# Sparse-masked cosine attention with residual layer norm: five hand-synchronised engines, split-fp16 matmuls, a looped projection phase and a pipelined attention phase

A Trainium2 kernel in raw Bass, reviewed for correctness before it was run.

## The reference

~~~python
import numpy as np
import jax
import jax.numpy as jnp
def _softmax(x, axis=-1):
    return jax.nn.softmax(x, axis=axis)
def _gelu(x):
    return jax.nn.gelu(x, approximate=True)
def _silu(x):
    return jax.nn.silu(x)
def _sigmoid(x):
    return jax.nn.sigmoid(x)
def _layernorm(x, axis=-1, eps=1e-5):
    m = jnp.mean(x, axis=axis, keepdims=True)
    v = jnp.var(x, axis=axis, keepdims=True)
    return (x - m) / jnp.sqrt(v + eps)
def _scatter_add(tgt, idx, src, axis=0):
    return tgt.at[idx].add(src)
def _segment_sum(src, seg, n):
    return jax.ops.segment_sum(src, seg, n)
kernel_name = 'mk_adj_resnorm_d1_adj_256_a2fd0e'
def setup_inputs(seed: int = 0):
    np.random.seed(seed)
    _w = jnp.asarray
    def _rec_inputs():
        import jax
        import jax.numpy as jnp
        _gk = jax.random.key(seed)
        x = -0.0005207 + 1.001 * jax.random.normal(jax.random.fold_in(_gk, 1), (8192, 256), jnp.float32)
        _a = jax.random.bernoulli(jax.random.fold_in(_gk, 2), 0.000976562, (8192, 8192))
        _a = jnp.logical_or(_a, jnp.swapaxes(_a, -1, -2))
        _a = jnp.logical_or(_a, jnp.eye(8192, dtype=bool))
        adj = _a.astype(jnp.int32)
        return x, adj
    x, adj = _rec_inputs()
    def _L0_gnn_setup():
        import jax, jax.numpy as jnp
        import numpy as np
        N, D, H = (8192, 256, 128)
        KEEP_RATIO = 0.5
        TEMP = 1.0
        COS_EPS = 0.0001
        NEG = -9000000000000000.0
        def _cos_normalize(x):
            n = jnp.linalg.norm(x, axis=-1, keepdims=True)
            return x / jnp.maximum(n, COS_EPS)
        key = jax.random.key(seed)
        k1, k2, k3, k4 = jax.random.split(key, 4)
        features = jax.random.normal(k1, (N, D), dtype=jnp.float32)
        adj = jax.random.randint(k2, (N, N), 0, 2, dtype=jnp.int32)
        Wq = jax.random.normal(k3, (H, D), dtype=jnp.float32) * 0.001
        Wk = jax.random.normal(k4, (H, D), dtype=jnp.float32) * 0.001
        return {'features': features, 'adj': adj, 'Wq': Wq, 'Wk': Wk}
    _L0_gnn_all = _L0_gnn_setup()
    _L0_gnn_in = {k: v for k, v in _L0_gnn_all.items() if k in ('Wq', 'Wk', )}
    del _L0_gnn_all
    return {
        "x": x,
        "adj": adj,
        "L0_gnn_Wq": _L0_gnn_in["Wq"],
        "L0_gnn_Wk": _L0_gnn_in["Wk"],
    }
def reference(x, adj, L0_gnn_Wq, L0_gnn_Wk):
    import jax
    import jax.numpy as jnp
    def _L0_gnn_ref(features, adj, Wq, Wk):
        import jax, jax.numpy as jnp
        import numpy as np
        N, D, H = (8192, 256, 128)
        KEEP_RATIO = 0.5
        TEMP = 1.0
        COS_EPS = 0.0001
        NEG = -9000000000000000.0
        def _cos_normalize(x):
            n = jnp.linalg.norm(x, axis=-1, keepdims=True)
            return x / jnp.maximum(n, COS_EPS)
        Qn = _cos_normalize(features @ Wq.T)
        Kn = _cos_normalize(features @ Wk.T)
        raw_att = Kn @ Qn.T
        att = jnp.where(adj > 0, raw_att, NEG) * TEMP
        att = jax.nn.softmax(att, axis=1)
        prop_fea = att @ features
        adj_mask = (jnp.sum(adj, axis=1) > 0).astype(features.dtype)[:, None]
        prop_fea = adj_mask * prop_fea + (1.0 - adj_mask) * features
        return (1.0 - KEEP_RATIO) * prop_fea + KEEP_RATIO * features
    x = _layernorm(x + _L0_gnn_ref(x, adj, L0_gnn_Wq, L0_gnn_Wk), axis=-1)
    return x
_drawn_inputs = setup_inputs
def setup_inputs(seed=0):
    import zlib
    import numpy as np
    out = dict(_drawn_inputs(seed))
    spreads = {}
    factors = {}
    for name, (base, spread) in spreads.items():
        noise = np.random.default_rng([zlib.crc32(name.encode()), seed]).standard_normal(out[name].shape)
        drawn = base * np.exp(spread * noise) if base else spread * noise
        out[name] = jnp.asarray(drawn.astype(out[name].dtype))
    for name, factor in factors.items():
        out[name] = (out[name] * factor).astype(out[name].dtype)
    return out
~~~

## The kernel

A first version; none has passed the check yet.

The kernel projects x to normalised Q and K in fp32 and splits Q, K and x into high and low fp16 halves. K goes through a DRAM scratch tensor. It then runs 16 row blocks of 32 steps, with scores, exponential, packed adjacency mask and weighted sum pipelined over PE, ScalarE and VectorE. Row sums come from a ones column appended to x, and residual and layer norm are folded into the next block's steps. All ordering is by explicit semaphores with counts computed from the loop index.

~~~python
from contextlib import ExitStack
import concourse.bass as bass
from concourse import mybir
FP32, FP16 = mybir.dt.float32, mybir.dt.float16
INT32, INT8 = mybir.dt.int32, mybir.dt.int8
ALU, ACT, AX = mybir.AluOpType, mybir.ActivationFunctionType, mybir.AxisListType
def adjacency_attention(nc, x, adj, w_q, w_k, out):
    N, D = x.shape
    H = w_q.shape[0]
    P = 128
    QUADS, LANES = 4, 32
    TB = 4
    BLOCKS = N // (P * TB)
    ROWS = P * TB
    DH = D // P
    XW = D + 1
    STEP = 2
    STEPS = N // P // STEP
    CHUNK_STEPS = 4
    CHUNKS = STEPS // CHUNK_STEPS
    CW = N // QUADS // CHUNKS
    GROUPS = ROWS // LANES
    HALF = CW // 2
    TURN = 8
    LAG = 2
    EB = 4
    TOTAL = BLOCKS * STEPS
    SCALE = 16.0
    NORM_MIN_SQ = 1e-4 ** 2
    EPS = 1e-5
    LOAD = 16 * QUADS
    x_tiles = x.rearrange("(q b c t) d -> b q c (t d)", q=QUADS, b=BLOCKS, c=LANES, t=TB)
    out_tiles = out.rearrange("(q b c t) d -> b q c (t d)", q=QUADS, b=BLOCKS, c=LANES, t=TB)
    adj_tiles = adj.rearrange("(r b c t) (q x w) -> b x q c t r w",
                              r=QUADS, b=BLOCKS, c=LANES, t=TB, q=QUADS, x=CHUNKS, w=CW)
    k_store = nc.dram_tensor("k_split", (BLOCKS, P, 2 * ROWS), FP16, kind="Internal").ap()
    ctx = ExitStack()
    with ctx:
        def sb(name, shape, dt):
            return ctx.enter_context(nc.sbuf_tensor(name, shape, dt))
        def sem(name):
            return ctx.enter_context(nc.semaphore(name))
        xh = sb("xh", [P, N // P, XW], FP16)
        xl = sb("xl", [P, N // P, D], FP16)
        qh = sb("qh", [P, N], FP16)
        ql = sb("ql", [P, N], FP16)
        kk = sb("kk", [P, 2, 2 * ROWS], FP16)
        raw = [sb(f"raw{i}", [P, GROUPS, CW], INT32) for i in range(2)]
        packed = sb("packed", [P, 2, GROUPS, HALF], INT8)
        mask = sb("mask", [P, 2, ROWS, TB], INT8)
        ex = sb("ex", [P, EB, STEP * ROWS], FP32)
        ph = sb("ph", [P, EB, STEP * ROWS], FP16)
        pl = sb("pl", [P, EB, STEP * ROWS], FP16)
        acc_s = sb("acc_s", [P, TB, XW], FP32)
        x_row = sb("x_row", [P, TB, D], FP32)
        y = sb("y", [P, TB, D], FP32)
        ident = sb("ident", [P, P], FP32)
        minus_half = sb("minus_half", [P, 2 * TB], FP32)
        w_nat = sb("w_nat", [P, 2, D], FP32)
        w_t = sb("w_t", [P, DH, 2 * H], FP32)
        ss = sb("ss", [P, 2 * TB], FP32)
        ss_c = sb("ss_c", [P, 2 * TB], FP32)
        rn = sb("rn", [P, 2 * TB], FP32)
        half_m = sb("half_m", [P, TB], FP32)
        r_max = sb("r_max", [P, TB], FP32)
        r_inv = sb("r_inv", [P, TB], FP32)
        r_half = sb("r_half", [P, TB], FP32)
        x_fac = sb("x_fac", [P, TB], FP32)
        stats = sb("stats", [P, TB, 6], FP32)
        mv = sb("mv", [P, TB, 2], FP32)
        var_e = sb("var_e", [P, TB], FP32)
        rstd = sb("rstd", [P, TB], FP32)
        xs = [x_row, y]
        xt = ex[:, 0, :]
        sq = ex[:, 1, :]
        qkn = ex[:, 2, :]
        k_split = [ph[:, i, :] for i in range(2)]
        acc = ctx.enter_context(nc.psum_tensor("acc", [P, TB, 512], FP32))
        sc = ctx.enter_context(nc.psum_tensor("sc", [P, 2, STEP, ROWS], FP32))
        xt_p = acc[:, 0:2, :].rearrange("p a (t d) -> p (a t) d", d=D)
        qk_p = acc[:, 2:4, :].rearrange("p a (t h) -> p (a t) h", h=2 * H)
        w_loaded, w_tr, w_ready = sem("w_loaded"), sem("w_tr"), sem("w_ready")
        const_set, ident_set = sem("const_set"), sem("ident_set")
        xs_loaded = [sem("xs_loaded0"), sem("xs_loaded1")]
        x_transposed, xt_copied, projected = sem("x_transposed"), sem("xt_copied"), sem("projected")
        squared, summed, clamped, rn_ready = sem("squared"), sem("summed"), sem("clamped"), sem("rn_ready")
        normed, qk_transposed, split_hi, split_lo = sem("normed"), sem("qk_transposed"), sem("split_hi"), sem("split_lo")
        x_hi, x_lo = sem("x_hi"), sem("x_lo")
        k_stored = [sem("k_stored0"), sem("k_stored1")]
        adj_loaded = [sem("adj_loaded0"), sem("adj_loaded1")]
        k_loaded = [sem("k_loaded0"), sem("k_loaded1")]
        k_next = sem("k_next")
        FIN = 5 + 5 * TB
        adj_packed, mask_ready = sem("adj_packed"), sem("mask_ready")
        scores_ready, exp_done, masked = sem("scores_ready"), sem("exp_done"), sem("masked")
        hi_done, lo_done, av_done = sem("hi_done"), sem("lo_done"), sem("av_done")
        acc_ready, acc_copied = sem("acc_ready"), sem("acc_copied")
        x_loaded, fin, rstd_ready, y_done, stored = sem("x_loaded"), sem("fin"), sem("rstd_ready"), sem("y_done"), sem("stored")
        block = ctx.enter_context(nc.Block())
        def turns(eng, turn, last_apart=False):
            ends = STEPS - TURN if last_apart else STEPS
            turn(0, 0)
            with_loop(eng, TURN, STEPS, TURN, lambda m: turn(0, m))
            def whole(i):
                turn(i, 0)
                with_loop(eng, TURN, STEPS, TURN, lambda m: turn(i, m))
            with_loop(eng, 1, BLOCKS - 1, 1, whole)
            turn(BLOCKS - 1, 0)
            with_loop(eng, TURN, ends, TURN, lambda m: turn(BLOCKS - 1, m))
            if last_apart:
                turn(BLOCKS - 1, ends)
        def with_loop(eng, start, stop, by, body):
            with eng.Fori(start // by, stop // by) as i:
                body(i * by)
        def wait(eng, s, value):
            if not isinstance(value, int) or value > 0:
                eng.wait_ge(s, value)
        @block.sync
        def _(sp):
            sp.dma_start(w_nat[:, 0, :], w_q).then_inc(w_loaded, 16)
            sp.dma_start(w_nat[:, 1, :], w_k).then_inc(w_loaded, 16)
            def load_x(dst, b, s):
                for q in range(QUADS):
                    sp.dma_start(dst[LANES * q:LANES * (q + 1)].rearrange("p t d -> p (t d)"),
                                 x_tiles[b, q]).then_inc(s, 16)
            def load_adj(i, c, slot):
                for q in range(QUADS):
                    sp.dma_start(raw[slot][LANES * q:LANES * (q + 1)], adj_tiles[i, c, q])\
                      .then_inc(adj_loaded[slot], 16)
            for u in range(2):
                load_x(xs[u], u, xs_loaded[u])
            for c in range(2):
                load_adj(0, c, c)
            def pair(j):
                for u in range(2):
                    b = 2 * j + u
                    sp.wait_ge(x_transposed, b + 1)
                    sp.wait_ge(x_lo, b + 1)
                    load_x(xs[u], b + 2, xs_loaded[u])
                    sp.wait_ge(split_lo, b + 1)
                    sp.wait_ge(split_hi, b + 1)
                    sp.dma_start(k_store[b], k_split[u]).then_inc(k_stored[u], 16)
            with_loop(sp, 0, BLOCKS // 2 - 1, 1, pair)
            for u in range(2):
                b = BLOCKS - 2 + u
                sp.wait_ge(split_lo, b + 1)
                sp.wait_ge(split_hi, b + 1)
                sp.dma_start(k_store[b], k_split[u]).then_inc(k_stored[u], 16)
            for u in range(2):
                sp.wait_ge(k_stored[u], 16 * (BLOCKS // 2))
            for u in range(2):
                sp.dma_start(kk[:, u, :], k_store[u]).then_inc(k_loaded[u], 16)
            sp.wait_ge(x_lo, BLOCKS)
            load_x(x_row, 0, x_loaded)
            def loads(i, c0):
                for u in range(2):
                    c = CHUNKS * i + c0 + u
                    sp.wait_ge(adj_packed, CHUNK_STEPS * (c - 1))
                    load_adj(i, c0 + u, u)
            def store_block(i):
                for q in range(QUADS):
                    sp.dma_start(out_tiles[i, q], y[LANES * q:LANES * (q + 1)].rearrange("p t d -> p (t d)"))\
                      .then_inc(stored, 16)
            with_loop(sp, 2, CHUNKS, 2, lambda c: loads(0, c))
            def later_block(i, more_k=True):
                loads(i, 0)
                loads(i, 2)
                loads(i, 4)
                sp.wait_ge(y_done, TB * i)
                store_block(i - 1)
                load_x(x_row, i, x_loaded)
                if more_k:
                    sp.wait_ge(scores_ready, STEPS * i)
                    nxt = i + 1
                    par = nxt % 2
                    sp.dma_start(kk[:, bass.ds(par, 1), :].rearrange("p a n -> p (a n)"), k_store[nxt])\
                      .then_inc(k_next, 16)
                loads(i, 6)
            with_loop(sp, 1, BLOCKS - 1, 1, later_block)
            later_block(BLOCKS - 1, False)
            sp.wait_ge(y_done, TB * BLOCKS)
            store_block(BLOCKS - 1)
            sp.wait_ge(stored, LOAD * BLOCKS)
        @block.gpsimd
        def _(pool):
            nc.gpsimd.memset(ident[:], 0.0).then_inc(ident_set, 1)
            pool.wait_ge(ident_set, 1)
            nc.gpsimd.affine_select(out=ident[:], in_=ident[:], compare_op=ALU.not_equal, fill=1.0, base=0,
                                    pattern=[[-1, P]], channel_multiplier=1).then_inc(ident_set, 1)
            nc.gpsimd.memset(minus_half[:], -0.5).then_inc(const_set, 1)
            nc.gpsimd.memset(xh[:, :, D:XW], 1.0).then_inc(const_set, 1)
            pool.wait_ge(const_set, 2)
            def pair(j):
                for u in range(2):
                    b = 2 * j + u
                    pool.wait_ge(xs_loaded[u], LOAD * (j + 1))
                    nc.gpsimd.tensor_copy(xh[:, bass.ds(TB * b, TB), 0:D], xs[u][:]).then_inc(x_hi, 1)
                    pool.wait_ge(x_hi, b + 1)
                    nc.gpsimd.tensor_tensor(xl[:, bass.ds(TB * b, TB), :], xs[u][:],
                                            xh[:, bass.ds(TB * b, TB), 0:D], ALU.subtract).then_inc(x_lo, 1)
                    pool.wait_ge(clamped, b + 1)
                    nc.gpsimd.tensor_tensor(rn[:], ss_c[:], minus_half[:], ALU.pow).then_inc(rn_ready, 1)
            with_loop(pool, 0, BLOCKS // 2, 1, pair)
            def rows_std(i):
                for t in range(TB):
                    pool.wait_ge(fin, FIN * i + 5 + 5 * (t + 1))
                    nc.gpsimd.tensor_tensor(rstd[:, t:t + 1], var_e[:, t:t + 1], minus_half[:, 0:1], ALU.pow)\
                      .then_inc(rstd_ready, 1)
            with_loop(pool, 0, BLOCKS, 1, rows_std)
        @block.scalar
        def _(act):
            act.wait_ge(w_tr, 1)
            nc.scalar.copy(w_t[:], acc[:, 0, :].rearrange("p (h n) -> p h n", h=DH)).then_inc(w_ready, 1)
            def split(b, u):
                act.wait_ge(qk_transposed, b + 1)
                nc.scalar.copy(qh[:, bass.ds(ROWS * b, ROWS)], sc[:, u, 0, :])
                nc.scalar.copy(k_split[u][:, 0:ROWS], sc[:, u, 1, :]).then_inc(split_hi, 1)
            def prep(j, first=False):
                for u in range(2):
                    b = 2 * j + u
                    act.wait_ge(x_transposed, b + 1)
                    if not (first and u == 0):
                        act.wait_ge(projected, b)
                    nc.scalar.copy(xt, xt_p.rearrange("p t d -> p (t d)")).then_inc(xt_copied, 1)
                    if not (first and u == 0):
                        if not first:
                            act.wait_ge(k_stored[1 - u], 16 * (j if u == 0 else j))
                        split(b - 1, 1 - u)
                    act.wait_ge(projected, b + 1)
                    if not (first and u == 0):
                        act.wait_ge(summed, b)
                    nc.scalar.activation(sq, qk_p.rearrange("p t h -> p (t h)"), ACT.Square).then_inc(squared, 1)
            prep(0, True)
            with_loop(act, 1, BLOCKS // 2, 1, prep)
            act.wait_ge(k_stored[1], 16 * (BLOCKS // 2 - 1))
            split(BLOCKS - 1, 1)
            def pack(c, slot, p):
                half, part = p // 2, p % 2
                g = GROUPS // 2
                if part == 0:
                    wait(act, mask_ready, CHUNK_STEPS * (c - 1) + 2 * (half + 1))
                nc.scalar.activation(packed[:, half, g * part:g * (part + 1), :],
                                     raw[slot][:, g * part:g * (part + 1), HALF * half:HALF * (half + 1)],
                                     ACT.Sign).then_inc(adj_packed, 1)
            act.wait_ge(adj_loaded[0], LOAD)
            for p in range(4):
                pack(0, 0, p)
            act.wait_ge(split_lo, BLOCKS)
            for u in range(2):
                act.wait_ge(k_stored[u], 16 * (BLOCKS // 2))
            def high(n, slot):
                wait(act, av_done, n - EB + 1)
                act.wait_ge(masked, n + 1)
                nc.scalar.copy(ph[:, slot, :], ex[:, slot, :]).then_inc(hi_done, 1)
            def copy_acc(i):
                wait(act, y_done, TB * i)
                for t in range(TB):
                    if t < TB - 1:
                        act.wait_ge(acc_ready, (TB - 1) * i + t + 1)
                    else:
                        act.wait_ge(av_done, STEPS * (i + 1))
                    nc.scalar.copy(acc_s[:, t, :], acc[:, t, 0:XW]).then_inc(acc_copied, 1)
            def turn(i, m0):
                n0 = STEPS * i + m0
                for s in range(TURN):
                    n = n0 + s
                    act.wait_ge(scores_ready, n + 1)
                    wait(act, lo_done, n - EB + 1)
                    nc.scalar.activation(ex[:, s % EB, :], sc[:, s % 2].rearrange("p a n -> p (a n)"), ACT.Exp,
                                         scale=1.0 / SCALE ** 2).then_inc(exp_done, 1)
                    if not (isinstance(n, int) and n == 0):
                        high(n - 1, (s - 1) % EB)
                    last = isinstance(n, int) and n >= TOTAL - CHUNK_STEPS
                    if not last:
                        slot = 1 - s // CHUNK_STEPS
                        c = CHUNKS * i + _div(m0, CHUNK_STEPS) + s // CHUNK_STEPS + 1
                        if s % CHUNK_STEPS == 0:
                            act.wait_ge(adj_loaded[slot], (LOAD // TURN) * (n0 + (TURN if slot else 2 * TURN)))
                        pack(c, slot, s % CHUNK_STEPS)
                    if isinstance(m0, int) and m0 == 0 and s == LAG - 1 and not (isinstance(i, int) and i == 0):
                        copy_acc(i - 1)
            turns(act, turn, last_apart=True)
            high(TOTAL - 1, (TOTAL - 1) % EB)
            copy_acc(BLOCKS - 1)
        @block.vector
        def _(dve):
            def split(b, u):
                dve.wait_ge(split_hi, b + 1)
                nc.vector.tensor_tensor(ql[:, bass.ds(ROWS * b, ROWS)], sc[:, u, 0, :],
                                        qh[:, bass.ds(ROWS * b, ROWS)], ALU.subtract)
                nc.vector.tensor_tensor(k_split[u][:, ROWS:2 * ROWS], sc[:, u, 1, :], k_split[u][:, 0:ROWS],
                                        ALU.subtract).then_inc(split_lo, 1)
            def prep(j, first=False):
                for u in range(2):
                    b = 2 * j + u
                    dve.wait_ge(squared, b + 1)
                    if not (first and u == 0):
                        dve.wait_ge(rn_ready, b)
                    nc.vector.reduce_sum(ss[:], sq.rearrange("p (a h) -> p a h", h=H), AX.X).then_inc(summed, 1)
                    dve.wait_ge(summed, b + 1)
                    nc.vector.tensor_scalar(ss_c[:], ss[:], NORM_MIN_SQ, SCALE ** -2, ALU.max, ALU.mult)\
                      .then_inc(clamped, 1)
                    if not (first and u == 0):
                        split(b - 1, 1 - u)
                        dve.wait_ge(qk_transposed, b)
                    dve.wait_ge(rn_ready, b + 1)
                    nc.vector.tensor_tensor(qkn.rearrange("p (a h) -> p a h", h=H),
                                            qk_p.rearrange("p t (a h) -> p (t a) h", h=H),
                                            rn[:].unsqueeze(2).to_broadcast([P, 2 * TB, H]), ALU.mult)\
                      .then_inc(normed, 1)
            prep(0, True)
            with_loop(dve, 1, BLOCKS // 2, 1, prep)
            split(BLOCKS - 1, 1)
            def transpose_mask(c, half):
                dve.wait_ge(adj_packed, CHUNK_STEPS * c + 2 * (half + 1))
                nc.vector.transpose(mask[:, half].rearrange("p r b -> p (r b)").bitcast(INT32),
                                    packed[:, half].rearrange("p g w -> p (g w)").bitcast(INT32))\
                  .then_inc(mask_ready, 2)
            def low(n, slot):
                dve.wait_ge(hi_done, n + 1)
                nc.vector.tensor_tensor(pl[:, slot, :], ex[:, slot, :], ph[:, slot, :], ALU.subtract)\
                  .then_inc(lo_done, 1)
            def chained(i, k):
                return FIN * i + k
            def row_factors(i):
                dve.wait_ge(acc_copied, TB * (i + 1))
                sums = acc_s[:, :, D]
                nc.vector.tensor_scalar(half_m[:], sums, 0.0, 0.5, ALU.is_gt, ALU.mult).then_inc(fin, 1)
                nc.vector.tensor_scalar(r_max[:], sums, 1e-30, None, ALU.max).then_inc(fin, 1)
                dve.wait_ge(fin, chained(i, 2))
                nc.vector.tensor_scalar(x_fac[:], half_m[:], -1.0, 2.0, ALU.mult, ALU.add).then_inc(fin, 1)
                nc.vector.reciprocal(r_inv[:], r_max[:]).then_inc(fin, 1)
                dve.wait_ge(fin, chained(i, 4))
                nc.vector.tensor_tensor(r_half[:], r_inv[:], half_m[:], ALU.mult).then_inc(fin, 1)
            def row_sums(i, t):
                k = 5 + 5 * t
                if t == 0:
                    dve.wait_ge(fin, chained(i, 5))
                    dve.wait_ge(x_loaded, LOAD * (i + 1))
                    wait(dve, stored, LOAD * i)
                nc.vector.tensor_scalar(y[:, t, :], x_row[:, t, :], x_fac[:, t:t + 1], None, ALU.mult)\
                  .then_inc(fin, 1)
                dve.wait_ge(fin, chained(i, k + 1))
                nc.vector.scalar_tensor_tensor(y[:, t, :], acc_s[:, t, 0:D], r_half[:, t:t + 1], y[:, t, :],
                                               ALU.mult, ALU.add).then_inc(fin, 1)
                dve.wait_ge(fin, chained(i, k + 2))
                nc.vector.bn_stats(stats[:, t, :], y[:, t, :]).then_inc(fin, 1)
                dve.wait_ge(fin, chained(i, k + 3))
                nc.vector.bn_aggr(mv[:, t, :], stats[:, t, :]).then_inc(fin, 1)
                dve.wait_ge(fin, chained(i, k + 4))
                nc.vector.tensor_scalar(var_e[:, t:t + 1], mv[:, t, 1:2], EPS, None, ALU.add).then_inc(fin, 1)
            def row_norm(i, t):
                dve.wait_ge(rstd_ready, TB * i + t + 1)
                nc.vector.tensor_scalar(y[:, t, :], y[:, t, :], mv[:, t, 0:1], rstd[:, t:t + 1],
                                        ALU.subtract, ALU.mult).then_inc(y_done, 1)
            transpose_mask(0, 0)
            def turn(i, m0):
                n0 = STEPS * i + m0
                for s in range(TURN):
                    n = n0 + s
                    c = CHUNKS * i + _div(m0, CHUNK_STEPS) + s // CHUNK_STEPS
                    q = s % CHUNK_STEPS
                    if q == 0:
                        transpose_mask(c, 1)
                    half, pair = q // 2, q % 2
                    dve.wait_ge(exp_done, n + 1)
                    dve.wait_ge(mask_ready, CHUNK_STEPS * c + 2 * (half + 1))
                    both = ex[:, s % EB, :].rearrange("p (a n) -> p a n", a=STEP)
                    nc.vector.scalar_tensor_tensor(
                        both, mask[:, half, :, STEP * pair:STEP * (pair + 1)].rearrange("p n a -> p a n"), 0.0,
                        both, ALU.is_gt, ALU.mult).then_inc(masked, 1)
                    if not (isinstance(n, int) and n == 0):
                        low(n - 1, (s - 1) % EB)
                    if q == CHUNK_STEPS - 1 and not (isinstance(n, int) and n == TOTAL - 1):
                        transpose_mask(c + 1, 0)
                    if isinstance(m0, int) and m0 == 0 and not (isinstance(i, int) and i == 0):
                        t = s - LAG - 1
                        if t == 0:
                            row_factors(i - 1)
                        if 0 <= t < TB:
                            row_sums(i - 1, t)
                        if 1 <= t <= TB:
                            row_norm(i - 1, t - 1)
            turns(dve, turn, last_apart=True)
            low(TOTAL - 1, (TOTAL - 1) % EB)
            row_factors(BLOCKS - 1)
            for t in range(TB):
                row_sums(BLOCKS - 1, t)
            for t in range(TB):
                row_norm(BLOCKS - 1, t)
        @block.tensor
        def _(pe):
            pe.wait_ge(ident_set, 2)
            pe.wait_ge(w_loaded, 32)
            for h in range(DH):
                for a in range(2):
                    last = nc.tensor.transpose(acc[:, 0, (2 * h + a) * H:(2 * h + a + 1) * H],
                                               w_nat[:, a, P * h:P * (h + 1)], ident[:])
            last.then_inc(w_tr, 1)
            pe.wait_ge(w_ready, 1)
            def transpose_qk(b, u):
                pe.wait_ge(normed, b + 1)
                for t in range(TB):
                    for a in range(2):
                        last = nc.tensor.transpose(sc[:, u, a, P * t:P * (t + 1)],
                                                   qkn[:, (2 * t + a) * H:(2 * t + a + 1) * H], ident[:])
                last.then_inc(qk_transposed, 1)
            def prep(j, first=False):
                for u in range(2):
                    b = 2 * j + u
                    pe.wait_ge(xs_loaded[u], LOAD * (j + 1))
                    if not (first and u == 0):
                        pe.wait_ge(xt_copied, b)
                    for t in range(TB):
                        for h in range(DH):
                            last = nc.tensor.transpose(xt_p[:, t, P * h:P * (h + 1)],
                                                       xs[u][:, t, P * h:P * (h + 1)], ident[:])
                    last.then_inc(x_transposed, 1)
                    if not (first and u == 0):
                        if not first:
                            pe.wait_ge(split_lo, b - 2)
                        transpose_qk(b - 1, 1 - u)
                    pe.wait_ge(xt_copied, b + 1)
                    for t in range(TB):
                        for h in range(DH):
                            last = nc.tensor.matmul(qk_p[:, t, :], xt[:, t * D + P * h:t * D + P * (h + 1)],
                                                    w_t[:, h, :], start=(h == 0), stop=(h == DH - 1))
                    last.then_inc(projected, 1)
            prep(0, True)
            with_loop(pe, 1, BLOCKS // 2, 1, prep)
            pe.wait_ge(split_lo, BLOCKS - 2)
            transpose_qk(BLOCKS - 1, 1)
            pe.wait_ge(split_lo, BLOCKS)
            pe.wait_ge(x_lo, BLOCKS)
            def scores(n, m0, s, k_off):
                wait(pe, exp_done, n - 1)
                for u in range(STEP):
                    at = P * (STEP * m0 + STEP * s + u)
                    q_hi, q_lo = qh[:, bass.ds(at, P)], ql[:, bass.ds(at, P)]
                    k_hi, k_lo = kk2[:, bass.ds(k_off, ROWS)], kk2[:, bass.ds(k_off + ROWS, ROWS)]
                    place = sc[:, s % 2, u, :]
                    nc.tensor.matmul(place, q_hi, k_hi, start=True, stop=False)
                    nc.tensor.matmul(place, q_hi, k_lo, start=False, stop=False)
                    last = nc.tensor.matmul(place, q_lo, k_hi, start=False, stop=True)
                last.then_inc(scores_ready, 1)
            kk2 = kk[:].rearrange("p a n -> p (a n)")
            def weighted(n, tile0, slot, first, last_step, i=None):
                pe.wait_ge(hi_done, n + 1)
                pe.wait_ge(lo_done, n + 1)
                for t in range(TB):
                    if first and not (isinstance(i, int) and i == 0):
                        pe.wait_ge(acc_copied, TB * (i - 1) + t + 1)
                    for u in range(STEP):
                        xh_u = xh[:, bass.ds(tile0 + u, 1), :].rearrange("p a d -> p (a d)")
                        xl_u = xl[:, bass.ds(tile0 + u, 1), :].rearrange("p a d -> p (a d)")
                        cols = slice(u * ROWS + P * t, u * ROWS + P * (t + 1))
                        nc.tensor.matmul(acc[:, t, 0:XW], ph[:, slot, cols], xh_u,
                                         start=(first and u == 0), stop=False)
                        nc.tensor.matmul(acc[:, t, 0:D], ph[:, slot, cols], xl_u, start=False, stop=False)
                        last = nc.tensor.matmul(acc[:, t, 0:XW], pl[:, slot, cols], xh_u, start=False,
                                                stop=(last_step and u == STEP - 1))
                    if last_step and t < TB - 1:
                        last.then_inc(acc_ready, 1)
                last.then_inc(av_done, 1)
            def turn(i, m0):
                n0 = STEPS * i + m0
                block_start = isinstance(m0, int) and m0 == 0
                if block_start:
                    if isinstance(i, int) and i == 0:
                        pe.wait_ge(k_loaded[0], 16)
                    elif isinstance(i, int) and i == 1:
                        pe.wait_ge(k_loaded[1], 16)
                    else:
                        wait(pe, k_next, 16 * (i - 1))
                k_off = 2 * ROWS * (i % 2)
                for s in range(TURN):
                    scores(n0 + s, m0, s, k_off)
                    if block_start:
                        m = (s - LAG) % STEPS
                        if isinstance(i, int) and i == 0 and s < LAG:
                            continue
                        weighted(n0 + s - LAG, STEP * m, (s - LAG) % EB, m == 0, m == STEPS - 1, i)
                    else:
                        weighted(n0 + s - LAG, STEP * m0 + STEP * (s - LAG), (s - LAG) % EB, False, False)
            turns(pe, turn)
            for n in range(TOTAL - LAG, TOTAL):
                weighted(n, STEP * (n % STEPS), n % EB, False, n == TOTAL - 1)
def _div(v, d):
    return v // d if isinstance(v, int) else v >> (d.bit_length() - 1)
def kernel(x, adj, L0_gnn_Wq, L0_gnn_Wk):
    import numpy as _np
    import concourse.bacc as _bacc
    from concourse import mybir as _mybir
    from concourse.bass_utils import run_bass_kernel_spmd as _run
    nc = _bacc.Bacc("TRN2", target_bir_lowering=False, num_devices=1)
    arrays, args = {}, []
    for name, a in (("x", x), ("adj", adj), ("w_q", L0_gnn_Wq), ("w_k", L0_gnn_Wk)):
        a = _np.ascontiguousarray(a)
        arrays[name] = a
        args.append(nc.dram_tensor(name, a.shape, _mybir.dt.from_np(a.dtype), kind="ExternalInput").ap())
    args.append(nc.dram_tensor("out", arrays["x"].shape, _mybir.dt.float32, kind="ExternalOutput").ap())
    adjacency_attention(nc, *args)
    r = _run(nc, [arrays], core_ids=[0])
    return r.results[0]["out"]
~~~

## The check

The check is the build for the chip, then a run in the instruction-level simulator with its race detector on. The run must end, and the outputs must be finite and agree with the reference within bounds. The ways it can end:

A. it passes
B. a data race: two accesses to the same memory (SBUF, PSUM or DRAM) that nothing orders, a PSUM bank conflict among them
C. a semaphore race: a wait that different increments can meet, or an increment or clear that is not ordered with a wait and can change what the wait sees
D. deadlock or hang: instructions wait on each other for ever, whether the build finds the cycle, the simulator stops, or the run times out
E. NaN or inf turns up in an output or on the way
F. wrong values: finite, but they differ from the reference by more than the check allows
G. a read of memory that was never written or still holds another tile's data, or an access out of bounds
H. the build refuses the kernel: no space, an operand or instruction that the hardware rules do not allow, or a check of the builder such as low-precision accumulation
I. the chip stops the program with an error

## The review, before the run

Sizes: `BLOCKS`=16, `STEPS`=32, `CHUNKS`=8, `TOTAL`=512. SBUF comes to about 194,000 bytes per partition, under the roughly 208 KiB that the Trainium skill (SBUF page) gives as usable. `acc` and `sc` take four PSUM banks each, exactly all eight.

**Projection phase, K staging buffers (least trusted).** `k_split[u]` is written by ScalarE (high half) and VectorE (low half). SP stores it to `k_store[b]`, incrementing `k_stored[u]` by 16. Slot 0 carries even blocks and slot 1 odd blocks. ScalarE may overwrite a slot only after its previous store, and guards this with `act.wait_ge(k_stored[1 - u], 16 * (j if u == 0 else j))`, placed before `split(b - 1, 1 - u)`.

- `u == 1`: the split is of block 2j into slot 0. Earlier slot-0 stores are blocks 0, 2, …, 2j-2, which is j stores. `16*j` is right.
- `u == 0`: the split is of block 2j-1 into slot 1. Earlier slot-1 stores are blocks 1, 3, …, 2j-3, which is j-1 stores. The wait asks for j, so it counts the store of the very block about to be split.

Trip j=1, u=0 (b=2):
- ScalarE copies `xt`, then waits for `k_stored[1] >= 16`.
- The only DMA that can give the first 16 is SP's `sp.dma_start(k_store[b], k_split[u])` in `pair(0)`, u=1, b=1.
- SP first waits `split_lo >= 2` and `split_hi >= 2`. The second `split_hi` increment comes from `split(1, 1)`, directly behind ScalarE's wait.
- ScalarE waits on SP and SP waits on ScalarE.

The others follow:
- VectorE stops at `squared >= 3`, since the Square comes after the split.
- Pool stops at `clamped >= 3`.
- PE transposes x block 3, then stops in `transpose_qk(2, 0)` at `normed >= 3`.

No other increment of `k_stored[1]` can come before the store of block 1. The tail guard before `split(BLOCKS - 1, 1)` asks for `16 * (BLOCKS // 2 - 1)`, the j-1 form, which confirms the intended count.

**Checked and found safe in the projection phase:**
- `xs[u]`: reloaded after `x_transposed >= b+1` and `x_lo >= b+1`, so both readers are done.
- `xt`, `xt_p`: ScalarE waits `projected >= b`; PE waits `xt_copied >= b`.
- `qk_p`: PE reaches the next projection after `normed >= b`, which also covers the Square.
- `qkn`: VectorE waits `qk_transposed >= b` before rewriting.
- `sc` slots: PE waits `split_lo >= b-2`, which covers block b-3 in the same slot.
- `ident`, `minus_half` and the ones column are written and waited for before use.

**Attention phase, read for completeness:**
- `sc`: `exp_done >= n-1` frees the slot of step n-2.
- `ex`: `lo_done >= n-3` frees step n-4. `ph` and `pl`: `av_done >= n-3`, reaching `low` through `hi_done`.
- `raw`: a reload of chunk c waits `adj_packed >= 4*(c-1)`. `adj_loaded` waits are 8*(n0+8) for slot 1 and 8*(n0+16) for slot 0, both whole multiples of 64.
- `packed`: `mask_ready >= 4*(c-1)+2*(half+1)` matches increments of 2.
- `acc`: one `start` per bank and block. Later matmuls accumulate on its bits, and bank t is reused after `acc_copied >= 4*(i-1)+t+1`.
- `FIN` = 25 matches 5 + 5×4 increments.

**Numerics.** Cosines are bounded, so exp without a max is safe. `SCALE` is applied to both operands and removed by `1/SCALE**2`. The three-term fp16 split is near fp32.

**Remaining doubt.** `load_adj` passes a [32,16,256] destination and a [32,4,4,256] source, which the builder might refuse. Other transfers match shapes by rearrange.

Chances: A 2%, B 2%, C 1%, D 89%, E 0.5%, F 1%, G 0.5%, H 3.5%, I 0.5%.

Forecast: D

## The result

The version deadlocked.

~~~text
DeadlockException: Deadlock detected!
simulate(): machine quiescent with 22 timeline(s) still parked — deadlock:
  core 0 I-135: parked on SemWait { wait: SyncWait { sync_type: semaphore, id: 117, ant_name: Some("split_lo"), wait_mode: sem_ge_reg, wait_value: None, wait_reg: Some("SP_tmp_81") }, receive_overhead_ns: 0 }
  core 0 I-1427: parked on SemWait { wait: SyncWait { sync_type: semaphore, id: 110, ant_name: Some("squared"), wait_mode: sem_ge_reg, wait_value: None, wait_reg: Some("DVE_tmp_1424") }, receive_overhead_ns: 11 }
  core 0 I-2341: parked on DeviceAcquire { device: Engine { engine: PE, component: WAIT_STAGE }, role: OTHER, parts: DeviceParts { mask: 65535, mode: 0 } }
  core 0 I-2341: parked on SemWait { wait: SyncWait { sync_type: semaphore, id: 114, ant_name: Some("normed"), wait_mode: sem_ge_reg, wait_value: None, wait_reg: Some("PE_tmp_2316") }, receive_overhead_ns: 29 }
  core 0 I-2342: parked on DeviceAcquire { device: Engine { engine: PE, component: WAIT_STAGE }, role: OTHER, parts: DeviceParts { mask: 65535, mode: 0 } }
  core 0 I-2343: parked on DeviceAcquire { device: Engine { engine: PE, component: WAIT_STAGE }, role: OTHER, parts: DeviceParts { mask: 65535, mode: 0 } }
  core 0 I-2344: parked on DeviceAcquire { device: Engine { engine: PE, component: WAIT_STAGE }, role: OTHER, parts: DeviceParts { mask: 65535, mode: 0 } }
  core 0 I-2345: parked on DeviceAcquire { device: Engine { engine: PE, component: WAIT_STAGE }, role: OTHER, parts: DeviceParts { mask: 65535, mode: 0 } }
  core 0 I-2346: parked on DeviceAcquire { device: Engine { engine: PE, component: WAIT_STAGE }, role: OTHER, parts: DeviceParts { mask: 65535, mode: 0 } }
  core 0 I-2347: parked on DeviceAcquire { device: Engine { engine: PE, component: WAIT_STAGE }, role: OTHER, parts: DeviceParts { mask: 65535, mode: 0 } }
  core 0 I-2348: parked on DeviceAcquire { device: Engine { engine: PE, component: WAIT_STAGE }, role: OTHER, parts: DeviceParts { mask: 65535, mode: 0 } }
  core 0 I-5258: parked on DeviceAcquire { device: Engine { engine: Pool, component: WAIT_STAGE }, role: OTHER, parts: DeviceParts { mask: 65535, mode: 0 } }
  core 0 I-584: parked on SemWait { wait: SyncWait { sync_type: semaphore, id: 112, ant_name: Some("clamped"), wait_mode: sem_ge_reg, wait_value: None, wait_reg: Some("Pool_tmp_573") }, receive_overhead_ns: 35 }
  core 0 I-666: parked on SemWait { wait: SyncWait { sync_type: semaphore, id: 121, ant_name: Some("k_stored1"), wait_mode: sem_ge_reg, wait_value: None, wait_reg: Some("Activation_tmp_663") }, receive_overhead_ns: 4 }
[cut]
~~~

## The repair

A later version passed the same check. Against the failing version:

~~~diff
--- before.py
+++ after.py
@@ -67,7 +67,11 @@
         r_half = sb("r_half", [P, TB], FP32)
         x_fac = sb("x_fac", [P, TB], FP32)
         stats = sb("stats", [P, TB, 6], FP32)
-        mv = sb("mv", [P, TB, 2], FP32)
+        mean = sb("mean", [P, TB], FP32)
+        diff = sb("diff", [P, TB], FP32)
+        diff_sq = sb("diff_sq", [P, TB], FP32)
+        var_sum = sb("var_sum", [P, TB], FP32)
+        var_mean = sb("var_mean", [P, TB], FP32)
         var_e = sb("var_e", [P, TB], FP32)
         rstd = sb("rstd", [P, TB], FP32)
         xs = [x_row, y]
@@ -90,7 +94,7 @@
         adj_loaded = [sem("adj_loaded0"), sem("adj_loaded1")]
         k_loaded = [sem("k_loaded0"), sem("k_loaded1")]
         k_next = sem("k_next")
-        FIN = 5 + 5 * TB
+        FIN = 5 + 3 * TB + 7
         adj_packed, mask_ready = sem("adj_packed"), sem("mask_ready")
         scores_ready, exp_done, masked = sem("scores_ready"), sem("exp_done"), sem("masked")
         hi_done, lo_done, av_done = sem("hi_done"), sem("lo_done"), sem("av_done")
@@ -202,10 +206,8 @@
                     nc.gpsimd.tensor_tensor(rn[:], ss_c[:], minus_half[:], ALU.pow).then_inc(rn_ready, 1)
             with_loop(pool, 0, BLOCKS // 2, 1, pair)
             def rows_std(i):
-                for t in range(TB):
-                    pool.wait_ge(fin, FIN * i + 5 + 5 * (t + 1))
-                    nc.gpsimd.tensor_tensor(rstd[:, t:t + 1], var_e[:, t:t + 1], minus_half[:, 0:1], ALU.pow)\
-                      .then_inc(rstd_ready, 1)
+                pool.wait_ge(fin, FIN * (i + 1))
+                nc.gpsimd.tensor_tensor(rstd[:], var_e[:], minus_half[:, 0:TB], ALU.pow).then_inc(rstd_ready, 1)
             with_loop(pool, 0, BLOCKS, 1, rows_std)
         @block.scalar
         def _(act):
@@ -224,7 +226,7 @@
                     nc.scalar.copy(xt, xt_p.rearrange("p t d -> p (t d)")).then_inc(xt_copied, 1)
                     if not (first and u == 0):
                         if not first:
-                            act.wait_ge(k_stored[1 - u], 16 * (j if u == 0 else j))
+                            act.wait_ge(k_stored[1 - u], 16 * (j - 1 + u))
                         split(b - 1, 1 - u)
                     act.wait_ge(projected, b + 1)
                     if not (first and u == 0):
@@ -313,6 +315,7 @@
             split(BLOCKS - 1, 1)
             def transpose_mask(c, half):
                 dve.wait_ge(adj_packed, CHUNK_STEPS * c + 2 * (half + 1))
+                wait(dve, masked, CHUNK_STEPS * (c - 1) + 2 * (half + 1))
                 nc.vector.transpose(mask[:, half].rearrange("p r b -> p (r b)").bitcast(INT32),
                                     packed[:, half].rearrange("p g w -> p (g w)").bitcast(INT32))\
                   .then_inc(mask_ready, 2)
@@ -333,7 +336,7 @@
                 dve.wait_ge(fin, chained(i, 4))
                 nc.vector.tensor_tensor(r_half[:], r_inv[:], half_m[:], ALU.mult).then_inc(fin, 1)
             def row_sums(i, t):
-                k = 5 + 5 * t
+                k = 5 + 3 * t
                 if t == 0:
                     dve.wait_ge(fin, chained(i, 5))
                     dve.wait_ge(x_loaded, LOAD * (i + 1))
@@ -345,13 +348,21 @@
                                                ALU.mult, ALU.add).then_inc(fin, 1)
                 dve.wait_ge(fin, chained(i, k + 2))
                 nc.vector.bn_stats(stats[:, t, :], y[:, t, :]).then_inc(fin, 1)
+            def row_moments(i):
+                k = 5 + 3 * TB
+                dve.wait_ge(fin, chained(i, k))
+                nc.vector.tensor_tensor(mean[:], stats[:, :, 1], stats[:, :, 4], ALU.add).then_inc(fin, 1)
+                nc.vector.tensor_tensor(diff[:], stats[:, :, 1], stats[:, :, 4], ALU.subtract).then_inc(fin, 1)
+                nc.vector.tensor_tensor(var_sum[:], stats[:, :, 2], stats[:, :, 5], ALU.add).then_inc(fin, 1)
                 dve.wait_ge(fin, chained(i, k + 3))
-                nc.vector.bn_aggr(mv[:, t, :], stats[:, t, :]).then_inc(fin, 1)
-                dve.wait_ge(fin, chained(i, k + 4))
-                nc.vector.tensor_scalar(var_e[:, t:t + 1], mv[:, t, 1:2], EPS, None, ALU.add).then_inc(fin, 1)
+                nc.vector.scalar_tensor_tensor(diff_sq[:], diff[:], 0.25, diff[:], ALU.mult, ALU.mult).then_inc(fin, 1)
+                nc.vector.tensor_scalar(var_mean[:], var_sum[:], 1.0 / D, EPS, ALU.mult, ALU.add).then_inc(fin, 1)
+                nc.vector.tensor_scalar(mean[:], mean[:], 0.5, None, ALU.mult).then_inc(fin, 1)
+                dve.wait_ge(fin, chained(i, k + 6))
+                nc.vector.tensor_tensor(var_e[:], var_mean[:], diff_sq[:], ALU.add).then_inc(fin, 1)
             def row_norm(i, t):
-                dve.wait_ge(rstd_ready, TB * i + t + 1)
-                nc.vector.tensor_scalar(y[:, t, :], y[:, t, :], mv[:, t, 0:1], rstd[:, t:t + 1],
+                dve.wait_ge(rstd_ready, i + 1)
+                nc.vector.tensor_scalar(y[:, t, :], y[:, t, :], mean[:, t:t + 1], rstd[:, t:t + 1],
                                         ALU.subtract, ALU.mult).then_inc(y_done, 1)
             transpose_mask(0, 0)
             def turn(i, m0):
@@ -379,13 +390,17 @@
                             row_factors(i - 1)
                         if 0 <= t < TB:
                             row_sums(i - 1, t)
-                        if 1 <= t <= TB:
-                            row_norm(i - 1, t - 1)
+                        if t == TB - 1:
+                            row_moments(i - 1)
+                        if t == TB:
+                            for tile in range(TB):
+                                row_norm(i - 1, tile)
             turns(dve, turn, last_apart=True)
             low(TOTAL - 1, (TOTAL - 1) % EB)
             row_factors(BLOCKS - 1)
             for t in range(TB):
                 row_sums(BLOCKS - 1, t)
+            row_moments(BLOCKS - 1)
             for t in range(TB):
                 row_norm(BLOCKS - 1, t)
         @block.tensor
~~~

## Which parts matter

Each of these was run through the same check:

- only the part of the repair at lines 227 to 227 (from `act.wait_ge(k_stored[1 - u], 16 * (j if u == 0 else j))`) of the failing version: failed with a data race ("RaceCondition: Single-core race (core 0) / WRITE(mask) without proper synchronization with prior op READ(mask) which is DVE instruction #88, but this WRITE is only synchronized with DVE instructions through #86. / Prior Instruction I-1496 : DVE TensorScalarPtr wait:S[mask_ready]>=4 out=[dt.float32@ex_set+3072:[[4096, 128], [1, 1024]]] in=[dt.int8@mask_set+2050:[[4096, 128], [1, 2], [4, 512]], 0, dt.float32@ex_set+3072:[[4096, 128], [1, 1024]]] op0=AluOpType.is_gt reverse0=False op1=AluOpType.mult reverse1=False apply_transpose=False is_tensor_scalar_addr")
- the repair without its part at lines 93 to 208 (from `FIN = 5 + 5 * TB`) of the failing version: read memory that it had not written, or went out of bounds ("RuntimeError: Attempt to read data for sbuf tensor var_e (id: 39) accessed memory that's uninitialized")
- the repair without its part at lines 316 to 336 (from `nc.vector.transpose(mask[:, half].rearrange("p r b -> p (r b)").bitcas`) of the failing version: failed with a data race ("RaceCondition: Single-core race (core 0) / WRITE(mask) without proper synchronization with prior op READ(mask) which is DVE instruction #88, but this WRITE is only synchronized with DVE instructions through #86. / Prior Instruction I-1484 : DVE TensorScalarPtr wait:S[mask_ready]>=4 out=[dt.float32@ex_set+3072:[[4096, 128], [1, 1024]]] in=[dt.int8@mask_set+2050:[[4096, 128], [1, 2], [4, 512]], 0, dt.float32@ex_set+3072:[[4096, 128], [1, 1024]]] op0=AluOpType.is_gt reverse0=False op1=AluOpType.mult reverse1=False apply_transpose=False is_tensor_scalar_addr")
- only the part of the repair at lines 93 to 208 (from `FIN = 5 + 5 * TB`) of the failing version: deadlocked, as before
- only the part of the repair at lines 316 to 336 (from `nc.vector.transpose(mask[:, half].rearrange("p r b -> p (r b)").bitcas`) of the failing version: deadlocked, as before
- the repair without its part at lines 227 to 227 (from `act.wait_ge(k_stored[1 - u], 16 * (j if u == 0 else j))`) of the failing version: deadlocked, as before

## Why

**The fault.** In ScalarE's `prep`, the line `act.wait_ge(k_stored[1 - u], 16 * (j if u == 0 else j))` asks for `16 * j` in both cases. It stands before `split(b - 1, 1 - u)`. For `u == 0` the split is of block 2j-1 into slot 1. Only blocks 1, 3, …, 2j-3 have been stored from that slot before, which is j-1 stores. The wait therefore counts the store of the block that has not yet been split.

**Code order at j = 1, u = 0 (b = 2).**
- ScalarE copies `xt` (`xt_copied` reaches 3), waits for `k_stored[1] >= 16`, then would run `split(1, 1)`, and after that the third Square.
- VectorE waits for `squared >= 3` first. Its own `split(1, 1)`, which gives the second `split_lo`, comes later in the same trip.
- SP, in `pair(0)` at u = 1, waits for `split_lo >= 2`, then `split_hi >= 2`. Only then does it issue the store of block 1, the first increment of `k_stored[1]`.

ScalarE waits for SP's store. SP waits for VectorE's split. VectorE waits for ScalarE's Square, which stands behind ScalarE's wait. The only other line that increments `k_stored[1]` is in SP's tail after the loop, which SP reaches only after this store.

The other parked waits are consequences. Pool needs `clamped >= 3`, which VectorE gives only after that Square. PE projects block 2, transposes x block 3 and stops in `transpose_qk(2, 0)` at `normed >= 3`. The tool names these five semaphores: `k_stored1`, `split_lo`, `squared`, `clamped` and `normed`.

**What removes it.** `16 * (j - 1 + u)` asks for j-1 stores for u = 0 and j stores for u = 1. At j = 1 and u = 0 it is zero and passes at once. Later trips still wait for the previous store from the slot, so the guard is corrected, not dropped. The repair without this line still deadlocks. This line alone gets past the deadlock.

**A second fault behind it.** With line 227 alone, the run stops on a race over `mask`. The named reader reads `ex_set+3072`, which is slot 3, and `mask_set+2050`, which is half 1, pair 1, and it waits for `mask_ready` 4. That is step n = 3 of chunk 0. The next writer of half 1 is `transpose_mask(1, 1)` at n = 4. Its only wait is `adj_packed >= 8`. ScalarE gives that count at n = 3, after `high(2)`, which has seen `masked >= 3` and so the multiplies through step 2, not that of step 3.

VectorE's order is multiply 2, `low(1)`, multiply 3. So #88 for multiply 3 and #86 for multiply 2 fit the message.

The added `wait(dve, masked, CHUNK_STEPS * (c - 1) + 2 * (half + 1))` asks for 4 there. It orders the write after the last read of that half. The repair without the part that holds this line ends in the same race. That part also changes `k = 5 + 5 * t`, which does not touch `mask`.

**What has nothing to do with the deadlock.** The layer-norm rewrite (`row_moments`, the new `FIN`, one Pool `pow` for four columns) does not touch these semaphores. The part with the new `FIN` and `rows_std`, taken alone, still deadlocks. Leaving that part out reads `var_e` unwritten: old Pool waits start at `fin >= 10`, while the new code writes `var_e` only at the 24th increment. That shows that this part cannot be left out of the rewrite.

**Not settled.** Whether line 227 plus the `masked` wait alone would pass is not run. The runs that failed with the `mask` race name a step of block 0, before any layer norm, so they say nothing of the old layer norm.

## On a chip

The deadlock would also hang a chip, because the cycle is made of the kernel's own semaphore waits; this rests on the code and on the Trainium skill (Debugging Trainium Hangs), which lists unsatisfiable semaphore waits as a cause of hangs. For the hidden race on `mask`, a later VectorE write over an earlier VectorE read, nothing shown settles whether a chip would go wrong.

## The review in hindsight

The review was right. The deciding step was counting the stores that can precede each split: "Earlier slot-1 stores are blocks 1, 3, …, 2j-3, which is j-1 stores. The wait asks for j". It then found the only DMA that could give the first 16 and placed it behind the split that was waiting. Its parked waits for VectorE, Pool and PE match the tool. It also used the tail guard, `16 * (BLOCKS // 2 - 1)`, as a second witness for the intended count.

One detail differs from the tool and one gap is real. It closed the cycle through `split_hi`, which is also a true cycle, whereas SP parks one line earlier on `split_lo`, so VectorE is part of the loop that the tool reports.

The attention list also checks `packed` against `mask_ready` but has no line for `mask` itself. Asking what orders `transpose_mask(1, 1)` after the step-3 multiply would have shown that `adj_packed >= 8` proves the multiplies through step 2 and not that of step 3. That race was hidden behind the deadlock and does not change the letter.

## What to carry to other kernels

For a buffer with alternating slots, write down for each trip which releases of that slot can already have happened, and compare that number with the wait, separately for each slot. A wait that needs the release of an item which its own engine produces only behind that wait cannot be met, if nothing else raises the semaphore. When a deadlock stops a kernel early, go on reviewing the later phases: here the next fault was a rewrite of a buffer on one engine with no wait that covered the last read, and the checker demanded such a wait although both instructions were on the same queue.
